# A change to a kernel

A Trainium2 kernel in raw Bass. Each change is traced through the code before it is run; then its result is given, and at the end why.

## The inputs

From the reference program:

~~~python
kernel_name = 'mk_perceiver_d2_seqx_r8_890e76'
~~~

The reference program's inputs, by name, type and shape:

~~~text
x: float32 [32, 64, 256]
ctx_512: float32 [32, 1601, 64]
L0_xattn_Wq: float32 [2048, 256]
L0_xattn_w_kc_q: float32 [16, 128, 192]
L0_xattn_w_kc_kv: float32 [16, 128, 64]
L0_xattn_W_qr: float32 [16, 192, 64]
L0_xattn_W_kr: float32 [16, 64, 64]
L0_xattn_Wo: float32 [256, 2048]
L0_attn_w_qkv: float32 [768, 256]
L0_attn_b_qkv: float32 [768]
L0_attn_w_out: float32 [256, 256]
L0_attn_b_out: float32 [256]
L0_ffn_Wr: float32 [16, 256]
L0_ffn_br: float32 [16]
L0_ffn_W1: float32 [1024, 256]
L0_ffn_W2: float32 [256, 1024]
L1_xattn_Wq: float32 [256, 256]
L1_xattn_Wkv_expand: float32 [512, 64]
L1_xattn_Wout: float32 [256, 256]
L1_attn_Wq: float32 [256, 2048]
L1_attn_bq: float32 [2048]
L1_attn_Wk: float32 [256, 128]
L1_attn_bk: float32 [128]
L1_attn_Wv: float32 [256, 128]
L1_attn_bv: float32 [128]
L1_attn_Wo: float32 [2048, 256]
L1_attn_bo: float32 [256]
L1_ffn_Wr: float32 [256, 8]
L1_ffn_We: float32 [8, 256, 256]
L1_ffn_be: float32 [8, 256]
~~~

## The kernel

This version passes the check below. Parts that the changes do not touch are left out, as marked.

~~~python
from contextlib import ExitStack
import concourse.bass as bass
from concourse import mybir
ALU = mybir.AluOpType
ACT = mybir.ActivationFunctionType
AX = mybir.AxisListType
F32 = mybir.dt.float32
F16 = mybir.dt.float16
I32 = mybir.dt.int32
P = 128
B, S, D = 32, 64, 256
L, DC = 1601, 64
H = 16
TOK = B * S
NT = TOK // P
KT = -(-L // P)
# ... lines 17 to 37 stand in the diff
SUMS_U, SPREAD_U, OUT_U = 7, 10, 15
SLOTS = [[(u, place) for u in range(FIRST_U[j], LAST_U + 1) for place in range(2) if place == 0 or u % 2 == 1] for j in range(2)]
def chunks_in(j, u, place):
    return [n for n in range(MAXES) if SLOTS[j][n * len(SLOTS[j]) // MAXES] == (u, place)]
# ... lines 42 to 44 left out
    def then(self, instruction, passed=None):
# ... lines 46 to 51 left out
def layernorm_rows(dve, steps, x_tiles, out_tiles, stats, mv, half_var, root, work, passed=None):
# ... lines 53 to 60 left out
    dve.tensor_scalar(half_var[:, 0:n], v, EPS, -0.5, ALU.add, ALU.mult)
    steps.then(dve.tensor_scalar(work[:, 0:n], v, EPS, None, ALU.add))
    steps.then(dve.tensor_scalar(root[:, 0:n].bitcast(I32), work[:, 0:n].bitcast(I32), 1, None, ALU.logical_shift_right))
    steps.then(dve.tensor_scalar(root[:, 0:n].bitcast(I32), root[:, 0:n].bitcast(I32), -1.0, float(0x5F3759DF), ALU.mult, ALU.add))
    for _ in range(3):
        steps.then(dve.tensor_tensor(work[:, 0:n], root[:, 0:n], root[:, 0:n], ALU.mult))
        steps.then(dve.tensor_tensor(work[:, 0:n], work[:, 0:n], half_var[:, 0:n], ALU.mult))
        steps.then(dve.scalar_tensor_tensor(out=root[:, 0:n], in0=work[:, 0:n], scalar=1.5, in1=root[:, 0:n], op0=ALU.add, op1=ALU.mult))
    for t in range(n):
        last = dve.tensor_scalar(out_tiles[t], x_tiles[t], mv[:, t, 0:1], root[:, t:t + 1], ALU.subtract, ALU.mult)
    return last
def part_one(nc, a, x_res, ident):
    with ExitStack() as ctx:
        def sb(name, shape, dt=F32):
            return ctx.enter_context(nc.sbuf_tensor(name, shape, dt))
# ... lines 76 to 82 stand in the diff
        sin = sb("sin", [P, KT, DC])
        raw = [sb(f"raw{j}", [P, KT, DC]) for j in range(2)]
        turned = sb("turned", [P, KT, DC])
        kv_pair = sb("kv_pair", [P, KT, 2, DC])
        kv = [sb(f"kv{j}", [P, KT, DC]) for j in range(2)]
        k_high = [sb(f"k_high{j}", [P, KEYS], F16) for j in range(2)]
        k_low = [sb(f"k_low{j}", [P, KEYS], F16) for j in range(2)]
        q_both = [sb(f"q_both{j}", [P, H, S], F16) for j in range(2)]
        q_shift = [sb(f"q_shift{j}", [P, H, S], F16) for j in range(2)]
        q_hi = sb("q_hi", [P, H // 2, P], F16)
# ... lines 93 to 110 stand in the diff
        rope_products = sem("rope_products")
        rope_done = sem("rope_done")
        const_made = sem("const_made")
        query_ready = sem("query_ready")
# ... lines 115 to 121 left out
        chunk_max = sem("chunk_max")
# ... lines 123 to 127 left out
        exp_done = sem("exp_done")
        value_done = sem("value_done")
        held_done = sem("held_done")
        sum_added = sem("sum_added")
        sum_ready = sem("sum_ready")
        inverted = sem("inverted")
        spread_ready = sem("spread_ready")
        doubled = sem("doubled")
        kv_filled = sem("kv_filled")
        norm_done = sem("norm_done")
        out_ready = sem("out_ready")
        x_added = sem("x_added")
        block = ctx.enter_context(nc.Block())
        def walk(engine, first, step):
            first()
            step(0, True, False)
            with engine.Fori(1, NT - 1) as i:
                step(i, False, False)
            step(NT - 1, False, True)
        @block.sync
        def _(sp):
# ... lines 149 to 151 left out
            sp.dma_start(pick[:, :, :], a["pick"]).then_inc(consts_in, 16)
            sp.dma_start(unpick[:, :, :], a["unpick"]).then_inc(consts_in, 16)
            for j in range(2):
                sp.dma_start(k_low[j][DC:P, :], a["k_rows"]).then_inc(consts_in, 16)
                sp.dma_start(q_shift[j][DC:P, :, :], a["q_rows"]).then_inc(consts_in, 16)
            def load(b, j):
                src = a["ctx"][bass.ds(b, 1), :, :].rearrange("a l d -> (a l) d")
                sp.dma_start(raw[j][0:FULL_P, :, :], src[0:FULL_P * KT, :].rearrange("(p t) d -> p t d", t=KT)).then_inc(keys_in[j], 16)
                sp.dma_start(raw[j][FULL_P:P, :, :], src[L - (P - FULL_P) * KT:L, :].rearrange("(p t) d -> p t d", t=KT)).then_inc(keys_in[j], 16)
# ... lines 161 to 163 left out
            def step(i, is_first, is_last):
# ... lines 165 to 167 left out
                        load(2 * i + j + 2, j)
            walk(sp, first, step)
        @block.gpsimd
        def _(pool):
# ... lines 172 to 193 stand in the diff
            def query_copy(tile):
                for piece in range(2):
                    act.wait_ge(query_ready, 2 * tile + piece + 1)
                    if not (isinstance(tile, int) and tile == 0):
                        act.wait_ge(stacked, 2 * tile)
                    act.activation(q_hi[:, 4 * piece:4 * piece + 4, :].rearrange("p a t -> p (a t)"), w_bank[piece][:, :], ACT.Copy).then_inc(query_high, 1)
            def key_copy(b, j, n):
                w = min(4 * P, KEYS - 512 * n)
                act.wait_ge(turned_ready, 4 * b + n + 1)
                act.activation(k_high[j][:, 512 * n:512 * n + w], w_bank[n % 2][:, 0:w], ACT.Copy).then_inc(key_high, 1)
            def double(b, j):
                act.wait_ge(rope_done, b + 1)
# ... lines 206 to 212 stand in the diff
                    act.wait_ge(shift_ready, 2 * b + c + 1)
                    act.activation(q_shift[j][DC:DC + 2, 8 * c:8 * c + 8, :].rearrange("p h s -> p (h s)"), w_bank[c][0:2, :], ACT.Copy).then_inc(shift_placed, 1)
            def first():
                act.wait_ge(consts_in, 16 * 9)
# ... lines 217 to 222 left out
            def step(i, is_first, is_last):
                for j in range(2):
                    b = 2 * i + j
                    ahead = not (is_last and j == 1)
# ... lines 227 to 243 stand in the diff
                            if u == 1:
                                fill_kv(b + 1, 1 - j, first_use=is_first and j == 0)
                            if u == 24:
# ... lines 247 to 257 stand in the diff
            def rope(b, j):
                dve.wait_ge(keys_in[j], 32 * ((b - j) // 2 + 1) if isinstance(b, int) else 16 * (b - j) + 32)
                if not (isinstance(b, int) and b == 0):
                    dve.wait_ge(turned_ready, 4 * b)
                    dve.wait_ge(kv_filled, b)
                dve.tensor_tensor(kv_pair[:, :, 0, :], raw[j][:, :, :], cos[:, :, :], ALU.mult).then_inc(rope_products, 1)
                dve.tensor_tensor(turned[:, :, 0:32], raw[j][:, :, 32:64], sin[:, :, 0:32], ALU.mult).then_inc(rope_products, 1)
                dve.tensor_tensor(turned[:, :, 32:64], raw[j][:, :, 0:32], sin[:, :, 32:64], ALU.mult).then_inc(rope_products, 1)
                dve.wait_ge(rope_products, 3 * b + 3)
                dve.tensor_tensor(kv_pair[:, :, 0, :], kv_pair[:, :, 0, :], turned[:, :, :], ALU.add).then_inc(rope_done, 1)
            def query_lows(tile):
                for piece in range(2):
# ... lines 270 to 272 left out
                    dve.tensor_tensor(lo, w_bank[piece][:, :], hi, ALU.subtract).then_inc(query_low, 1)
            def stack(b, j):
                if not (isinstance(b, int) and b < 2):
                    dve.wait_ge(score_ready, UNITS * (b - 1))
                dve.wait_ge(query_low, 2 * (b // 2) + 2 if isinstance(b, int) else b - j + 2)
                for e in range(2):
                    src = slice(DC * e, DC * e + DC)
                    dve.tensor_copy(q_both[j][0:DC, e::2, :], q_hi[src, :, S * j:S * j + S])
                    dve.tensor_copy(q_shift[j][0:DC, e::2, :], q_hi[src, :, S * j:S * j + S])
                    last = dve.tensor_copy(q_both[j][DC:P, e::2, :], q_lo[src, :, S * j:S * j + S])
                last.then_inc(stacked, 1)
            def key_lows(b, j):
                for n in range(4):
                    w = min(4 * P, KEYS - 512 * n)
                    dve.wait_ge(key_high, 4 * b + n + 1)
# ... lines 288 to 294 stand in the diff
                dve.wait_ge(max_steps, 2 * b + 1)
                dve.tensor_copy(neg_max2[:, :, 0], neg_max[:, :]).then_inc(max_steps, 1)
                dve.wait_ge(max_steps, 2 * b + 2)
                dve.tensor_tensor(neg_max2[:, :, 1], neg_max[:, :], neg_max2[:, :, 0], ALU.subtract).then_inc(shift_known, 1)
# ... lines 299 to 311 stand in the diff
                dve.tensor_tensor(xt, w_bank[0][:, 0:D], xt, ALU.add).then_inc(x_added, 1)
            def first():
                dve.memset(inv[:, :], 0.0).then_inc(const_made, 1)
                dve.wait_ge(consts_in, 16 * 9)
# ... lines 316 to 319 left out
                for n in range(MAXES):
# ... lines 321 to 323 left out
            def step(i, is_first, is_last):
                for j in range(2):
                    b = 2 * i + j
                    ahead = not (is_last and j == 1)
                    behind = not (is_first and j == 0)
# ... lines 329 to 332 left out
                        key_lows(b + 1, 1 - j)
                    for u in range(UNITS):
                        if ahead:
                            for n in chunks_in(j, u, 0) + chunks_in(j, u, 1):
# ... lines 337 to 344 stand in the diff
                        shift(b + 1)
                    if not is_last:
# ... lines 347 to 354 stand in the diff
            def queries(tile, after):
                for piece in range(2):
                    after(piece)
                    for pair in range(4):
                        for c in range(2):
                            h = 8 * piece + 2 * pair
                            last = pe.matmul(w_bank[piece][:, P * pair:P * pair + P],
                                             to_query[:, c, h:h + 2, :].rearrange("p h d -> p (h d)"),
                                             y_cols[:, c, bass.ds(tile * P, P)], start=(c == 0), stop=(c == 1))
                    last.then_inc(query_ready, 1)
            def turn_keys(b, j, n):
                for t in range(4 * n, min(4 * n + 4, KT)):
                    last = pe.transpose(w_bank[n % 2][:, P * (t % 4):P * (t % 4) + P],
# ... lines 368 to 379 stand in the diff
                for c in range(2):
                    for g in range(4 * c, 4 * c + 4):
# ... lines 382 to 416 stand in the diff
                queries(0, lambda piece: None)
                pe.wait_ge(doubled, 1)
                for n in range(4):
# ... lines 420 to 426 left out
                for n in range(MAXES):
# ... lines 428 to 431 left out
            def step(i, is_first, is_last):
                for j in range(2):
# ... lines 434 to 436 left out
                    behind = not (is_first and j == 0)
                    pe.wait_ge(shift_placed, 2 * b + 2)
                    for u in range(UNITS):
                        if not (is_first and j == 0 and u < 2):
                            pe.wait_ge(exp_done, UNITS * b + u - 1)
# ... lines 442 to 454 left out
                        if ahead:
                            for n in chunks_in(j, u, 0):
                                if n == 0:
                                    pe.wait_ge(stacked, nb + 1)
# ... lines 459 to 480 stand in the diff
                                    pe.wait_ge(key_high, 4 * nb + (CH * (n + 1) - 1) // 512 + 1)
                                chunk(nb, 1 - j, n)
                        if u == OUT_U and j == 0 and not is_first:
                            project(i - 1)
                        if ahead and u == 24:
# ... lines 486 to 500 stand in the diff
    with ExitStack() as ctx:
        def sb(name, shape, dt=F32):
            return ctx.enter_context(nc.sbuf_tensor(name, shape, dt))
        def sem(name):
            return ctx.enter_context(nc.semaphore(name))
        wq = sb("wq", [P, H, D])
# ... lines 507 to 513 stand in the diff
        y = sb("y", [P, 2, GT, D])
        stats = sb("stats", [P, GT, 6])
        mv = sb("mv", [P, GT, 2])
        half_var = sb("half_var", [P, GT])
        root = sb("root", [P, GT])
        work = sb("work", [P, GT])
        bank = [ctx.enter_context(nc.psum_tensor(f"fold_bank{k}", [P, 512], F32)) for k in range(8)]
        x_in = sem("x_in")
        weights_in = sem("weights_in")
# ... lines 523 to 525 left out
        rows_ready = sem("rows_ready")
        cols_ready = sem("cols_ready")
        cols_copied = sem("cols_copied")
        block = ctx.enter_context(nc.Block())
# ... lines 530 to 547 stand in the diff
                    pe.wait_ge(job_copied, n - FB + 1)
                return bank[n % FB]
            for c in range(2):
                for g in range(2):
                    out = begin()
                    for h in range(HG):
                        last = pe.matmul(out[0:96, DC * h:DC * h + DC], wqr[:, HG * g + h, 96 * c:96 * c + 96], wkr[:, HG * g + h, :], start=True, stop=True)
                    last.then_inc(job_ready, 1)
                    n += 1
            for g in range(2):
                out = begin()
                pe.wait_ge(job_copied, 4)
                for h in range(HG):
                    for c in range(2):
                        last = pe.matmul(out[:, DC * h:DC * h + DC], wkc[:, c, HG * g + h, :], qr_kr[:, c, HG * g + h, :], start=(c == 0), stop=(c == 1))
                last.then_inc(job_ready, 1)
                n += 1
            for c in range(2):
                for g in range(2):
                    out = begin()
                    pe.wait_ge(job_copied, 6)
                    for h in range(HG):
# ... lines 570 to 579 stand in the diff
            for g in range(NG):
                pe.wait_ge(rows_ready, g + 1)
                for c in range(2):
                    if g >= 2:
# ... lines 584 to 589 left out
        def _(act):
            for n, dst in enumerate(dests):
                act.wait_ge(job_ready, n + 1)
                src = bank[n % FB][0:dst.shape[0], :]
                act.activation(dst, src.rearrange("p (h d) -> p h d", d=dst.shape[-1]), ACT.Copy).then_inc(job_copied, 1)
            for g in range(NG):
                for c in range(2):
                    act.wait_ge(cols_ready, 2 * g + c + 1)
                    act.activation(y_cols[:, c, GTOK * g:GTOK * g + GTOK], bank[FB + (2 * g + c) % 4][:, :], ACT.Copy).then_inc(cols_copied, 1)
# ... lines 599 to 614 left out
HD = D // H
# ... lines 616 to 621 left out
def rank_below(dve, steps, logits, n, tri, diff, order, rank, keep, top):
    shape = [P, GT, n, n]
    flat = [t.rearrange("p t i j -> p (t i j)") for t in (diff, order)]
    steps.then(dve.tensor_tensor(diff, logits.unsqueeze(2).broadcast_to(shape), logits.unsqueeze(3).broadcast_to(shape), ALU.subtract))
    steps.then(dve.scalar_tensor_tensor(out=order.rearrange("p t i j -> p t (i j)"), in0=diff.rearrange("p t i j -> p t (i j)"), scalar=0.0,
                                        in1=tri.unsqueeze(1).broadcast_to([P, GT, n * n]), op0=ALU.is_equal, op1=ALU.mult))
    steps.then(dve.scalar_tensor_tensor(out=flat[1], in0=flat[0], scalar=0.0, in1=flat[1], op0=ALU.is_gt, op1=ALU.add))
    steps.then(dve.tensor_reduce(rank, order, AX.X, ALU.add))
    steps.then(dve.tensor_scalar(keep, rank, top - 0.5, None, ALU.is_lt))
def part_two(nc, a, out_dram, x_res, ident):
    with ExitStack() as ctx:
        def sb(name, shape, dt=F32):
            return ctx.enter_context(nc.sbuf_tensor(name, shape, dt))
        def sem(name):
            return ctx.enter_context(nc.semaphore(name))
# ... lines 637 to 643 left out
        x_wk = sb("x_wk", [DC, D])
        x_wv = sb("x_wv", [DC, D])
# ... lines 646 to 650 left out
        causal = sb("causal", [P, S])
# ... lines 652 to 658 left out
        bank = [ctx.enter_context(nc.psum_tensor(f"bank{k}", [P, 512], F32)) for k in range(8)]
# ... lines 660 to 688 left out
        ctx_first = sb("ctx_first", [DC, 2 * GT, 2, S])
        xq = sb("xq", [P, 2, GTOK])
        xk1 = sb("xk1", [P, GTOK])
        wide_k = [sb(f"wide_k{c}", [P, 2 * GT, HPC, S]) for c in range(2)]
        pair_v = sb("pair_v", [P, 2 * GT, HPC, PV])
        xs = [sb(f"xs{k}", [P, HPC, S]) for k in range(2)]
        xmax = sb("xmax", [P, 2, HPC])
        xp = [sb(f"xp{k}", [P, HPC * S]) for k in range(2)]
        xpt = [sb(f"xpt{k}", [P, 4, P]) for k in range(2)]
        xinv = sb("xinv", [P, GT, H])
# ... lines 699 to 732 left out
        spread_ready = sem("spread_ready")
# ... lines 734 to 769 left out
        block = ctx.enter_context(nc.Block())
# ... lines 771 to 792 left out
        def _(pool):
            with pool.Fori(0, NG) as g:
                def add_row(s, n):
# ... lines 796 to 798 left out
                    pool.tensor_tensor(rows, rows, att_row[s][:, :].unsqueeze(1).broadcast_to([P, GT, D]), ALU.add).then_inc(bias_added, 1)
                add_row(0, LN2 * g)
                pool.wait_ge(xk1_copied, g + 1)
                pool.tensor_tensor(wide_k[1][:, :, :, :], xk1[:, :].rearrange("p (b s) -> p b s", s=S).unsqueeze(2).broadcast_to([P, 2 * GT, HPC, S]),
                                   head_mask[:, :].unsqueeze(1).unsqueeze(3).broadcast_to([P, 2 * GT, HPC, S]), ALU.mult).then_inc(wide1_done, 1)
                for n in range(SM):
                    pool.wait_ge(xs_max, SM * g + n + 1)
                    pool.tensor_tensor(xs[n % 2][:, :, :], xs[n % 2][:, :, :], xmax[:, n % 2, :].unsqueeze(2).broadcast_to([P, HPC, S]), ALU.subtract).then_inc(xs_shifted, 1)
                add_row(1, LN2 * g + 3)
        @block.scalar
        def _(act):
            with act.Fori(0, NG) as g:
                def cols(n):
                    act.wait_ge(cols_ready, 2 * n + 1)
                    act.activation(yt[:, 0, :], bank[0][:, :], ACT.Copy).then_inc(cols_by_act, 1)
                def attention(s, n):
                    cols(LN2 * g + 3 * s)
                    lins = 4 - 2 * s
                    before = 6 * g + 4 * s
                    for c in range(lins):
                        act.wait_ge(lin_ready, before + c + 1)
                        act.activation(lin[:, c, :], bank[2 + c][:, :], ACT.Identity, bias=att_b[s][:, c:c + 1]).then_inc(lin_copied, 1)
                    act.wait_ge(att_steps, ATT_STEPS * n + 3)
                    for t in range(GT):
                        last = act.activation(att_p[:, t, :], masked[:, t, :], ACT.Exp, bias=att_shift[:, t:t + 1], scale=SCALE[s], accum_out=att_sum[:, t:t + 1])
                    last.then_inc(att_exp, 1)
                    act.wait_ge(att_turned, n + 1)
                    act.activation(att_pt[:, :], bank[1][:, :], ACT.Copy).then_inc(att_turned_copied, 1)
                attention(0, 2 * g)
                cols(LN2 * g + 1)
                for c in range(HC):
                    act.wait_ge(hidden_ready, HC * g + c + 1)
                    act.activation(hidden[:, c, :], bank[3 + c % 2][:, :], ACT.Gelu).then_inc(gelu_done, 1)
                    if c == 3:
                        act.wait_ge(keep_turned, g + 1)
                        act.activation(keep_t[:, :], bank[7][0:NB0, :], ACT.Copy).then_inc(keep_copied, 1)
                cols(LN2 * g + 2)
                for c in range(2):
                    act.wait_ge(xq_ready, 2 * g + c + 1)
                    act.activation(xq[:, c, :], bank[2 + c][:, :], ACT.Copy).then_inc(xq_copied, 1)
                act.wait_ge(xk_ready, 2 * g + 2)
                act.activation(xk1[:, :], bank[5][:, :], ACT.Copy).then_inc(xk1_copied, 1)
                for n in range(SM + 1):
                    if n < SM:
                        act.wait_ge(xs_shifted, SM * g + n + 1)
                        act.activation(xp[n % 2][:, :], xs[n % 2][:, :, :].rearrange("p h s -> p (h s)"), ACT.Exp, scale=float(HD) ** -0.5).then_inc(xp_done, 1)
                    if n >= 1:
                        act.wait_ge(xpt_ready, SM * g + n)
                        act.activation(xpt[(n - 1) % 2][:, :, :].rearrange("p a q -> p (a q)"), bank[4 + (n - 1) % 2][:, :], ACT.Copy).then_inc(xpt_copied, 1)
                act.wait_ge(xot_ready, 2 * g + 1)
                act.activation(xot[:, 0, :], bank[0][:, :], ACT.Copy).then_inc(xot_by_act, 1)
# ... lines 850 to 852 left out
                act.activation(gate[:, :, :], gate[:, :, :], ACT.Exp).then_inc(gate_exp, 1)
                act.wait_ge(gate_turned, g + 1)
                act.activation(gate_t[:, :], bank[7][0:NE, :], ACT.Copy).then_inc(gate_copied, 1)
        @block.vector
        def _(dve):
            with dve.Fori(0, NG) as g:
# ... lines 859 to 897 left out
                for c in range(HC):
                    dve.wait_ge(spread_ready, HC * g + c + 1)
                    dve.wait_ge(gelu_done, HC * g + c + 1)
                    dve.tensor_tensor(hidden[:, c, :], bank[5 + c % 2][:, :], hidden[:, c, :], ALU.mult).then_inc(hidden_masked, 1)
# ... lines 902 to 907 left out
                dve.tensor_tensor(wide_k[0][:, :, :, :], bank[4][:, :].rearrange("p (b s) -> p b s", s=S).unsqueeze(2).broadcast_to([P, 2 * GT, HPC, S]),
                                  head_mask[:, :].unsqueeze(1).unsqueeze(3).broadcast_to([P, 2 * GT, HPC, S]), ALU.mult).then_inc(wide0_done, 1)
# ... lines 910 to 915 left out
                def finish(t):
# ... lines 917 to 920 left out
                    for e in range(2):
                        last = dve.tensor_tensor(xo[:, t, :].rearrange("p (a e d) -> p a e d", e=2, d=HD)[:, :, e, :], pv[:, :, HD * e:HD * e + HD],
                                                 xinv[:, t, e::2].unsqueeze(2).broadcast_to([P, HPC, HD]), ALU.mult)
                    last.then_inc(xo_done, 1)
                for n in range(SM):
# ... lines 926 to 928 left out
                    dve.tensor_tensor(xs[n % 2][:, :, :], bank[2 + n % 2][:, :].rearrange("p (h s) -> p h s", s=S),
                                      causal[:, :].unsqueeze(1).broadcast_to([P, HPC, S]), ALU.add).then_inc(xs_masked, 1)
                    dve.wait_ge(xs_masked, SM * g + n + 1)
                    dve.tensor_reduce(xmax[:, n % 2, :], xs[n % 2][:, :, :], AX.X, ALU.max).then_inc(xs_max, 1)
# ... lines 933 to 938 left out
                for k in range(2):
                    dve.wait_ge(xout_ready, 2 * g + k + 1)
                    last = dve.tensor_tensor(x_tiles(g, 2 * k, 2), bank[2 + k][:, :], x_tiles(g, 2 * k, 2), ALU.add)
# ... lines 942 to 948 left out
                steps.then(dve.tensor_reduce(top[:, :], lg, AX.X, ALU.max))
                dve.tensor_tensor(gate[:, :, :], lg, top[:, :].unsqueeze(2).broadcast_to([P, GT, NE]), ALU.subtract).then_inc(gate_shifted, 1)
# ... lines 951 to 955 left out
                steps.then(dve.tensor_tensor(gate[:, :, :], gate[:, :, :], keep[:, :, 0:NE], ALU.mult))
                steps.then(dve.tensor_reduce(gsum[:, :], gate[:, :, :], AX.X, ALU.add))
                steps.then(dve.reciprocal(ginv[:, :], gsum[:, :]))
                steps.then(dve.tensor_tensor(gate[:, :, :], gate[:, :, :], ginv[:, :].unsqueeze(2).broadcast_to([P, GT, NE]), ALU.mult))
                for t in range(GT):
                    for e in range(NE):
# ... lines 962 to 966 left out
                        dve.scalar_tensor_tensor(out=x_tile(g, t), in0=bank[3 + e // 2][:, D * (e % 2):D * (e % 2) + D], scalar=gate[:, t, e:e + 1],
                                                 in1=x_tile(g, t), op0=ALU.mult, op1=ALU.add).then_inc(expert_added, 1)
                dve.wait_ge(expert_added, GT * NE * (g + 1))
                dve.wait_ge(gate_bias_ready, g + 1)
                for k in range(2):
                    last = dve.tensor_tensor(x_tiles(g, 2 * k, 2), bank[k][:, :], x_tiles(g, 2 * k, 2), ALU.add)
                last.then_inc(x_new, 1)
        @block.tensor
        def _(pe):
            with pe.Fori(0, NG) as g:
# ... lines 977 to 1039 left out
                for c in range(HC):
                    if c >= 2:
                        pe.wait_ge(hidden_masked, HC * g + c - 1)
                    pe.matmul(bank[5 + c % 2][:, :], spread[:, c, :], keep_t[:, :], start=True, stop=True).then_inc(spread_ready, 1)
# ... lines 1044 to 1065 left out
                for n in range(SM + 2):
                    if n < SM:
                        t, c = divmod(n, 2)
                        if n >= 2:
                            pe.wait_ge(xs_masked, SM * g + n - 1)
                        for b2 in range(2):
                            last = pe.matmul(bank[2 + n % 2][S * b2:S * b2 + S, :], xq[:, c, P * t + S * b2:P * t + S * b2 + S],
# ... lines 1073 to 1082 left out
                    if n >= 2:
                        m = n - 2
                        t, c = divmod(m, 2)
# ... lines 1086 to 1088 left out
                        for a2 in range(4):
                            pair = 4 * c + a2
                            for b2 in range(2):
                                last = pe.matmul(bank[6 + t % 2][S * b2:S * b2 + S, PV * pair:PV * pair + PV], xpt[m % 2][:, a2, S * b2:S * b2 + S],
# ... lines 1093 to 1129 left out
def fold_values(nc, a, bank, att_vo, att_row, loads):
    with ExitStack() as ctx:
        def sb(name, shape, dt=F32):
            return ctx.enter_context(nc.sbuf_tensor(name, shape, dt))
        def sem(name):
            return ctx.enter_context(nc.semaphore(name))
# ... lines 1136 to 1140 left out
        wo1 = sb("wo1", [P, H, D])
# ... lines 1142 to 1145 left out
        weights_in = sem("weights2_in")
# ... lines 1147 to 1150 left out
        block = ctx.enter_context(nc.Block())
# ... lines 1152 to 1154 left out
        def _(sp):
            for dst, name in own:
                sp.dma_start(dst, a[name]).then_inc(own_in, 16)
            for dst, name in loads:
                sp.dma_start(dst, a[name]).then_inc(weights_in, 16)
            sp.wait_ge(weights_in, 16 * len(loads))
# ... lines 1161 to 1176 left out
        def _(act):
            for s in range(2):
                act.wait_ge(joined, 2 * s + 1)
                act.activation(att_vo[s][:, :, :].rearrange("p k d -> p (k d)"), bank[2 * s][:, :], ACT.Copy).then_inc(joined_copied, 1)
        @block.vector
        def _(dve):
            dve.wait_ge(own_in, 16 * len(own))
            dve.tensor_reduce(wo1_sum[:, :], wo1[:, :, :].rearrange("p h d -> p d h"), AX.X, ALU.add).then_inc(heads_summed, 1)
            for s, bo in enumerate((bo0, bo1)):
                dve.wait_ge(joined, 2 * s + 2)
                dve.tensor_tensor(att_row[s][:, :], bank[2 * s + 1][:, 0:D], bo[:, :], ALU.add).then_inc(rows_made, 1)
def bass_perceiver_two_layers(nc, a, out):
    with ExitStack() as ctx:
        x_res = ctx.enter_context(nc.sbuf_tensor("x_res", [P, NT, D], F32))
        ident = ctx.enter_context(nc.sbuf_tensor("ident", [P, P], F32))
        part_one(nc, a, x_res, ident)
        part_two(nc, a, out, x_res, ident)
def _layouts(i):
    import numpy as np
    c = np.ascontiguousarray
    f = np.float32
    pos = np.concatenate([np.arange(FULL_P * KT).reshape(FULL_P, KT),
                          np.arange(L - (P - FULL_P) * KT, L).reshape(P - FULL_P, KT)])
    inv = (f(1.0) / (f(10000.0) ** (np.arange(0, DC, 2, dtype=f) / f(DC)))).astype(f)
    freqs = (pos[:, :, None].astype(f) * inv).astype(f)
    sin = np.repeat(np.sin(freqs), 2, axis=-1).astype(f)
    cos = np.repeat(np.cos(freqs), 2, axis=-1).astype(f)
    sin[:, :, :DC // 2] *= -1
    repeated = np.zeros((P, KT), bool)
    repeated[FULL_P:] = pos[FULL_P:] < FULL_P * KT
    k_rows = np.zeros((P - DC, KT, P), np.float16)
    k_rows[0:2] = 1
    k_rows[2] = np.where(repeated.T, -30000.0, 0.0)
    q_rows = np.zeros((P - DC, H, S), np.float16)
    q_rows[2] = 1
    out = {
# ... lines 1213 to 1219 stand in the diff
        "wqr": i["L0_xattn_W_qr"].transpose(2, 0, 1), "wkr": i["L0_xattn_W_kr"].transpose(2, 0, 1),
        "wkv": i["L0_xattn_w_kc_kv"].transpose(1, 0, 2),
        "wo": i["L0_xattn_Wo"].reshape(D, H, P).transpose(2, 1, 0),
    }
    tok = np.arange(P)
    tri = lambda n: np.broadcast_to((np.arange(n)[None, :] < np.arange(n)[:, None]).astype(f).reshape(1, n * n), (P, n * n))
    rows = lambda v: np.broadcast_to(v[None, :], (P, v.shape[0]))
    chunks = lambda w: w.reshape(2, P, -1).transpose(1, 0, 2)
    spread = np.zeros((NB0, HC, P), np.float16)
    spread[(np.arange(HF) // (HF // NB0)), np.arange(HF) // P, np.arange(HF) % P] = 1
    pair_v = np.zeros((P, 2 * GT, HPC, PV), f)
    pair_v[:S, :, :, 2 * HD] = 1
    pair_v[S:, :, :, 2 * HD + 1] = 1
    w_qkv, b_qkv = i["L0_attn_w_qkv"], i["L0_attn_b_qkv"]
    first = i["ctx_512"][:, :S, :].transpose(2, 0, 1)
    out |= {
        "att0_w": w_qkv[:2 * D].reshape(4, P, 2, P).transpose(3, 2, 0, 1), "att0_b": b_qkv[:2 * D].reshape(4, P).T,
        "att1_w": np.stack([i["L1_attn_Wv"], i["L1_attn_Wk"]]).reshape(2, 2, P, P).transpose(2, 1, 0, 3),
        "att1_b": np.stack([i["L1_attn_bv"], i["L1_attn_bk"]], axis=1),
        "wv0": w_qkv[2 * D:].reshape(2, P, D).transpose(1, 0, 2), "wo0": chunks(i["L0_attn_w_out"].T),
        "bv0": np.broadcast_to(b_qkv[2 * D:].reshape(2, P).T[:, :, None], (P, 2, P)), "bo0": rows(i["L0_attn_b_out"]),
        "wv1": i["L1_attn_Wv"].T, "wo1": i["L1_attn_Wo"].reshape(H, P, D).transpose(1, 0, 2),
        "bv1": np.broadcast_to(i["L1_attn_bv"][:, None], (P, P)), "bo1": rows(i["L1_attn_bo"]),
        "router0": chunks(i["L0_ffn_Wr"].T), "router0_b": rows(i["L0_ffn_br"]),
        "w1": chunks(i["L0_ffn_W1"].T), "w2": i["L0_ffn_W2"].T.reshape(HC, P, D).transpose(1, 0, 2),
        "x_wq": chunks(i["L1_xattn_Wq"].T), "x_wk": i["L1_xattn_Wkv_expand"][:D].T, "x_wv": i["L1_xattn_Wkv_expand"][D:].T,
        "x_wo": chunks(i["L1_xattn_Wout"].T),
        "router1": chunks(i["L1_ffn_Wr"]), "experts": i["L1_ffn_We"].reshape(NE, 2, P, D).transpose(2, 1, 0, 3), "expert_b": i["L1_ffn_be"],
        "block_mask": np.where((tok[:, None] // S) == (tok[None, :] // S), 0.0, -1e30).astype(f),
        "causal": np.where(np.arange(S)[None, :] <= (tok % S)[:, None], 0.0, -1e30).astype(f),
        "head_mask": ((tok[:, None] // HD) == np.arange(HPC)[None, :]).astype(f),
        "pair_mask": ((np.arange(D)[None, :] // HD % 2) == (tok[:, None] // S)).astype(f),
        "tri0": tri(NB0), "tri1": tri(NE), "spread": spread, "pair_v": pair_v,
        "ctx_first": np.stack([first, first], axis=2),
    }
    return {k: c(v) for k, v in out.items()}
def kernel(**inputs):
# ... lines 1257 to 1262 left out
    for name, v in _layouts({k: _np.asarray(v) for k, v in inputs.items()}).items():
        arrays[f"in_{name}"] = v
        args[name] = nc.dram_tensor(f"in_{name}", v.shape, _mybir.dt.from_np(v.dtype), kind="ExternalInput").ap()
# ... lines 1266 to 1268 left out
    return r.results[0]["out"].reshape(B, S, D)
~~~

## The check

Each version is built for the chip and then run in the instruction-level simulator with its race detector on. The run must end, and the outputs must be finite and agree with the reference within bounds. A version can fail by a data race, a semaphore race, a deadlock, NaN or inf, wrong values, a read of memory that it has not written, or a refusal by the build. The simulator fills memory that was never written with NaN and refuses most reads of bytes that still belong to an earlier tile.

## Change 1, to the kernel above

~~~diff
--- before.py
+++ after.py
@@ -17,21 +17,18 @@
 KEYS = KT * P
 FULL_P = L // KT
 QC = H * S
-PAIRS = 2 * (-(-KT // 2))
+HH = H // 2
 UNITS = 2 * KT
 CH = 416
 NCH = KEYS // CH
 QT = QC // P
 MAXES = QT * NCH
-RING = PAIRS // 2
+MR = 3
+RING = 7
 GT = 4
 NG = NT // GT
 GTOK = GT * P
 EPS = 1e-5
-def pair_of(u):
-    return divmod(u, 2) if u < UNITS - 2 else (PAIRS - 2 + u - (UNITS - 2), 0)
-def units_through(k):
-    return min(2 * k + 2, UNITS - 2) + max(0, k - (PAIRS - 3))
 FIRST_U = (5, 6)
 LAST_U = 22
 TURN_U = (1, 2)
@@ -76,7 +73,7 @@
         def sem(name):
             return ctx.enter_context(nc.semaphore(name))
         to_query = sb("to_query", [P, 2, H, DC])
-        to_out = sb("to_out", [P, H, D])
+        to_out = sb("to_out", [P, HH, D])
         y_cols = sb("y_cols", [P, 2, TOK])
         fold(nc, a, x_res, ident, to_query, to_out, y_cols)
         cos = sb("cos", [P, KT, DC])
@@ -93,18 +90,18 @@
         q_lo = sb("q_lo", [P, H // 2, P], F16)
         ident16 = sb("ident16", [P, P], F16)
         pick = sb("pick", [P, QT, QT])
-        unpick = sb("unpick", [P, QT, P])
+        unpick = sb("unpick", [P, QT // 2, P])
         maxes = sb("maxes", [P, QT, NCH])
         neg_max = sb("neg_max", [P, QT])
         neg_max2 = sb("neg_max2", [P, QT, 2], F16)
         probs = [sb(f"probs{r}", [P, 2, 512]) for r in range(RING)]
-        sums = [sb(f"sums{j}", [P, 2, 2, 512]) for j in range(2)]
-        held = sb("held", [P, 2, 512])
+        sums = [sb(f"sums{j}", [P, 2, 512]) for j in range(2)]
+        held = sb("held", [P, 512])
         inv = sb("inv", [P, P])
-        mixed = sb("mixed", [P, H, 2, S])
+        mixed = sb("mixed", [P, HH, 2, S])
         s_bank = [ctx.enter_context(nc.psum_tensor(f"s_bank{k}", [P, 512], F32)) for k in range(2)]
-        m_bank = [ctx.enter_context(nc.psum_tensor(f"m_bank{k}", [P, 512], F32)) for k in range(2)]
-        v_bank = [ctx.enter_context(nc.psum_tensor(f"v_bank{k}", [P, 512], F32)) for k in range(2)]
+        m_bank = [ctx.enter_context(nc.psum_tensor(f"m_bank{k}", [P, 512], F32)) for k in range(MR)]
+        v_bank = ctx.enter_context(nc.psum_tensor("v_bank", [P, 512], F32))
         w_bank = [ctx.enter_context(nc.psum_tensor(f"w_bank{k}", [P, 512], F32)) for k in range(2)]
         consts_in = sem("consts_in")
         keys_in = [sem(f"keys_in{j}") for j in range(2)]
@@ -172,22 +169,16 @@
             def step(i, is_first, is_last):
                 for j in range(2):
                     b = 2 * i + j
-                    done = PAIRS * b
-                    for k in range(2, PAIRS):
-                        tp, half = divmod(k, 2)
-                        pool.wait_ge(exp_done, UNITS * b + units_through(k))
-                        if tp == 1:
+                    for k in range(1, KT):
+                        pool.wait_ge(exp_done, UNITS * b + 2 * k + 2)
+                        if k == 1:
                             if not is_first:
                                 pool.wait_ge(sum_ready, b - 1)
-                            op = pool.tensor_tensor(sums[j][:, half, :, :], probs[half][:, :, :], probs[k % RING][:, :, :], ALU.add)
+                            before = probs[0]
                         else:
-                            pool.wait_ge(sum_added, done + k - 3)
-                            w = 2 if 2 * tp + 1 < KT else 1
-                            op = pool.tensor_tensor(sums[j][:, half, 0:w, :], sums[j][:, half, 0:w, :], probs[k % RING][:, 0:w, :], ALU.add)
-                        op.then_inc(sum_added, 1)
-                        if k >= PAIRS - 2:
-                            pool.wait_ge(sum_added, done + (PAIRS - 3 if half == 0 else PAIRS - 1))
-                            pool.tensor_tensor(sums[j][:, half, 0, :], sums[j][:, half, 0, :], sums[j][:, half, 1, :], ALU.add).then_inc(sum_added, 1)
+                            pool.wait_ge(sum_added, (KT - 1) * b + k - 1)
+                            before = sums[j]
+                        pool.tensor_tensor(sums[j][:, :, :], before[:, :, :], probs[k % RING][:, :, :], ALU.add).then_inc(sum_added, 1)
             walk(pool, lambda: None, step)
         @block.scalar
         def _(act):
@@ -206,7 +197,7 @@
                 act.activation(kv_pair[:, :, 1, :], kv_pair[:, :, 0, :], ACT.Copy).then_inc(doubled, 1)
             def fill_kv(b, j, first_use=False):
                 if not first_use:
-                    act.wait_ge(value_done, PAIRS * (b - 1))
+                    act.wait_ge(value_done, KT * (b - 1))
                 act.activation(kv[j][:, :, :], kv_pair[:, :, 0, :], ACT.Copy).then_inc(kv_filled, 1)
             def shift_copy(b, j):
                 for c in range(2):
@@ -227,17 +218,17 @@
                     if ahead:
                         double(b + 1, 1 - j)
                     for u in range(UNITS):
-                        k, t2 = pair_of(u)
+                        k, half = divmod(u, 2)
                         act.wait_ge(score_ready, UNITS * b + u + 1)
-                        if t2 == 0 and not (is_first and j == 0 and k < RING):
-                            act.wait_ge(value_done, PAIRS * b + k - RING + 1)
-                            kk = k - RING
-                            bb = b
-                            if kk < 0:
-                                kk, bb = kk + PAIRS, b - 1
-                            done = kk + 1 if kk < 2 else (kk if kk == PAIRS - 1 else kk - 1)
-                            act.wait_ge(sum_added, PAIRS * bb + done)
-                        act.activation(probs[k % RING][:, t2, :], s_bank[u % 2][:, :], ACT.Exp).then_inc(exp_done, 1)
+                        if half == 0 and not (is_first and j == 0 and k < RING):
+                            last = k - RING
+                            batch = b
+                            if last < 0:
+                                last = max(t for t in range(k, KT, RING))
+                                batch = b - 1
+                            act.wait_ge(value_done, KT * batch + last + 1)
+                            act.wait_ge(sum_added, (KT - 1) * batch + max(last, 1))
+                        act.activation(probs[k % RING][:, half, :], s_bank[u % 2][:, :], ACT.Exp).then_inc(exp_done, 1)
                         if ahead:
                             if j == 1 and u == 1:
                                 query_copy(i + 1)
@@ -247,11 +238,10 @@
                                 shift_copy(b + 1, 1 - j)
                             if 0 <= u - TURN_U[j] < 4:
                                 key_copy(b + 1, 1 - j, u - TURN_U[j])
-                    for half in range(2):
-                        act.wait_ge(value_done, PAIRS * (b + 1))
-                        if not (is_first and j == 0):
-                            act.wait_ge(norm_done, 2 * b)
-                        act.activation(held[:, half, :], v_bank[half][:, :], ACT.Copy).then_inc(held_done, 1)
+                    act.wait_ge(value_done, KT * (b + 1))
+                    if not (is_first and j == 0):
+                        act.wait_ge(norm_done, b)
+                    act.activation(held[:, :], v_bank[:, :], ACT.Copy).then_inc(held_done, 1)
             walk(act, first, step)
         @block.vector
         def _(dve):
@@ -288,7 +278,7 @@
                     dve.tensor_tensor(k_low[j][0:DC, 512 * n:512 * n + w], w_bank[n % 2][0:DC, 0:w], k_high[j][0:DC, 512 * n:512 * n + w], ALU.subtract).then_inc(key_low, 1)
             def chunk(b, n):
                 dve.wait_ge(chunk_ready, MAXES * b + n + 1)
-                dve.tensor_reduce(maxes[:, n // NCH, n % NCH:n % NCH + 1], m_bank[n % 2][:, 0:CH], AX.X, ALU.max).then_inc(chunk_max, 1)
+                dve.tensor_reduce(maxes[:, n // NCH, n % NCH:n % NCH + 1], m_bank[n % MR][:, 0:CH], AX.X, ALU.max).then_inc(chunk_max, 1)
             def shift(b):
                 dve.wait_ge(chunk_max, MAXES * (b + 1))
                 dve.tensor_reduce(neg_max[:, :], maxes[:, :, :], AX.X, ALU.max, negate=True).then_inc(max_steps, 1)
@@ -299,13 +289,13 @@
             def invert(b):
                 dve.wait_ge(sum_ready, b + 1)
                 dve.reciprocal(inv[0:QT, :], w_bank[0][0:QT, 0:P]).then_inc(inverted, 1)
-            def normalise(b, j, half, tile):
-                dve.wait_ge(spread_ready, 2 * b + half + 1)
-                dve.wait_ge(held_done, 2 * b + half + 1)
-                if j == 0 and not (isinstance(b, int) and b == 0) and half == 0:
+            def normalise(b, j, tile):
+                dve.wait_ge(spread_ready, b + 1)
+                dve.wait_ge(held_done, b + 1)
+                if j == 0 and not (isinstance(b, int) and b == 0):
                     dve.wait_ge(out_ready, tile)
-                dve.tensor_tensor(mixed[:, 8 * half:8 * half + 8, j, :], held[:, half, :].rearrange("p (h s) -> p h s", h=8),
-                                  w_bank[half][:, :].rearrange("p (h s) -> p h s", h=8), ALU.mult).then_inc(norm_done, 1)
+                dve.tensor_tensor(mixed[:, :, j, :], held[:, :].rearrange("p (h s) -> p h s", h=HH),
+                                  w_bank[1][:, :].rearrange("p (h s) -> p h s", h=HH), ALU.mult).then_inc(norm_done, 1)
             def add_out(tile):
                 dve.wait_ge(out_ready, tile + 1)
                 xt = x_res[:, bass.ds(tile, 1), :].rearrange("p a d -> p (a d)")
@@ -337,8 +327,8 @@
                                 chunk(b + 1, n)
                         if behind and u == SUMS_U:
                             invert(b - 1)
-                        if behind and u in (SPREAD_U, SPREAD_U + 1):
-                            normalise(b - 1, 1 - j, u - SPREAD_U, i)
+                        if behind and u == SPREAD_U:
+                            normalise(b - 1, 1 - j, i)
                         if u == OUT_U and j == 0 and not is_first:
                             add_out(i - 1)
                     if ahead:
@@ -347,8 +337,7 @@
                         rope(b + 2, j)
             walk(dve, first, step)
             invert(B - 1)
-            for half in range(2):
-                normalise(B - 1, 1, half, NT - 1)
+            normalise(B - 1, 1, NT - 1)
             add_out(NT - 1)
         @block.tensor
         def _(pe):
@@ -368,12 +357,12 @@
                                         kv_pair[:, t, :, :].rearrange("p a d -> p (a d)"), ident[:, :])
                 last.then_inc(turned_ready, 1)
             def chunk(b, j, n, first_batch=False):
-                if n >= 2:
-                    pe.wait_ge(chunk_max, MAXES * b + n - 1)
+                if n >= MR:
+                    pe.wait_ge(chunk_max, MAXES * b + n - MR + 1)
                 elif not first_batch:
-                    pe.wait_ge(chunk_max, MAXES * b + n - 1)
+                    pe.wait_ge(chunk_max, MAXES * b)
                 g, c = divmod(n, NCH)
-                pe.matmul(m_bank[n % 2][:, 0:CH], q_both[j][:, 2 * g:2 * g + 2, :].rearrange("p h s -> p (h s)"),
+                pe.matmul(m_bank[n % MR][:, 0:CH], q_both[j][:, 2 * g:2 * g + 2, :].rearrange("p h s -> p (h s)"),
                           k_high[j][:, CH * c:CH * c + CH], start=True, stop=True).then_inc(chunk_ready, 1)
             def shift_rows(b, j):
                 pe.wait_ge(shift_known, b + 1)
@@ -382,35 +371,30 @@
                         last = pe.matmul(w_bank[c][0:2, P * (g % 4):P * (g % 4) + P], neg_max2[:, g, :], ident16[:, :], start=True, stop=True)
                     last.then_inc(shift_ready, 1)
             def score(b, j, u):
-                k, t2 = pair_of(u)
-                tp, half = divmod(k, 2)
-                t = 2 * tp + t2
+                t, half = divmod(u, 2)
                 keys = slice(P * t, P * t + P)
                 cols = slice(8 * half, 8 * half + 8)
                 pe.matmul(s_bank[u % 2][:, :], k_high[j][:, keys], q_both[j][:, cols, :].rearrange("p h s -> p (h s)"), start=True, stop=False)
                 pe.matmul(s_bank[u % 2][:, :], k_low[j][:, keys], q_shift[j][:, cols, :].rearrange("p h s -> p (h s)"), start=False, stop=True).then_inc(score_ready, 1)
-            def values(b, j, k):
-                tp, half = divmod(k, 2)
-                for t2 in range(2):
-                    t = 2 * tp + t2
-                    if t < KT:
-                        last = pe.matmul(v_bank[half][DC * t2:DC * t2 + DC, :], kv[j][:, t, :], probs[k % RING][:, t2, :],
-                                         start=(tp == 0), stop=(t + 2 >= KT))
+            def values(b, j, t):
+                for half in range(2):
+                    last = pe.matmul(v_bank[DC * half:DC * half + DC, :], kv[j][:, t, :], probs[t % RING][:, half, :],
+                                     start=(t == 0), stop=(t == KT - 1))
                 last.then_inc(value_done, 1)
             def add_keys(b, j):
-                pe.wait_ge(sum_added, PAIRS * (b + 1))
+                pe.wait_ge(sum_added, (KT - 1) * (b + 1))
                 for g in range(QT):
-                    last = pe.matmul(w_bank[0][0:QT, 0:P], pick[:, g, :], sums[j][:, g // 4, 0, P * (g % 4):P * (g % 4) + P], start=(g == 0), stop=(g == QT - 1))
+                    last = pe.matmul(w_bank[0][0:QT, 0:P], pick[:, g, :], sums[j][:, g // 4, P * (g % 4):P * (g % 4) + P], start=(g == 0), stop=(g == QT - 1))
                 last.then_inc(sum_ready, 1)
-            def spread_inverse(b, half):
+            def spread_inverse(b):
                 pe.wait_ge(inverted, b + 1)
-                for g in range(4):
-                    last = pe.matmul(w_bank[half][:, P * g:P * g + P], unpick[:, 4 * half + g, :], inv[:, :], start=True, stop=True)
+                for g in range(QT // 2):
+                    last = pe.matmul(w_bank[1][:, P * g:P * g + P], unpick[:, g, :], inv[:, :], start=True, stop=True)
                 last.then_inc(spread_ready, 1)
             def project(tile):
-                pe.wait_ge(norm_done, 4 * tile + 4)
-                for h in range(H):
-                    last = pe.matmul(w_bank[0][:, 0:D], mixed[:, h, :, :].rearrange("p j s -> p (j s)"), to_out[:, h, :], start=(h == 0), stop=(h == H - 1))
+                pe.wait_ge(norm_done, 2 * tile + 2)
+                for h in range(HH):
+                    last = pe.matmul(w_bank[0][:, 0:D], mixed[:, h, :, :].rearrange("p j s -> p (j s)"), to_out[:, h, :], start=(h == 0), stop=(h == HH - 1))
                 last.then_inc(out_ready, 1)
             def first():
                 pe.wait_ge(consts_in, 16 * 9)
@@ -459,22 +443,22 @@
                                 if n < NCH:
                                     pe.wait_ge(key_high, 4 * nb + (CH * (n + 1) - 1) // 512 + 1)
                                 chunk(nb, 1 - j, n)
-                        k = pair_of(u)[0]
-                        if (u < UNITS - 2 and u % 2 == 1 and k >= 1) or u >= UNITS - 2:
-                            pe.wait_ge(exp_done, UNITS * b + units_through(k - 1))
-                            if k - 1 < 2 and behind:
-                                pe.wait_ge(held_done, 2 * b)
-                            if k - 1 == 0:
+                        t = u // 2
+                        if u % 2 == 1 and t >= 1:
+                            pe.wait_ge(exp_done, UNITS * b + 2 * t)
+                            if t == 1:
+                                if behind:
+                                    pe.wait_ge(held_done, b)
                                 pe.wait_ge(kv_filled, b + 1)
-                            values(b, j, k - 1)
+                            values(b, j, t - 1)
                         if behind and u == SUMS_U:
                             if ahead:
                                 pe.wait_ge(key_low, 4 * nb + 3)
                             add_keys(b - 1, 1 - j)
-                        if behind and u in (SPREAD_U, SPREAD_U + 1):
+                        if behind and u == SPREAD_U:
                             if ahead:
                                 pe.wait_ge(key_low, 4 * nb + 4)
-                            spread_inverse(b - 1, u - SPREAD_U)
+                            spread_inverse(b - 1)
                         if ahead:
                             for n in chunks_in(j, u, 1):
                                 if n < NCH:
@@ -486,15 +470,14 @@
                             if j == 0 and not is_first:
                                 pe.wait_ge(x_added, i)
                             elif behind:
-                                pe.wait_ge(norm_done, 2 * b)
+                                pe.wait_ge(norm_done, b)
                             shift_rows(nb, 1 - j)
                     pe.wait_ge(exp_done, UNITS * (b + 1))
-                    values(b, j, PAIRS - 1)
+                    values(b, j, KT - 1)
             walk(pe, first, step)
-            pe.wait_ge(norm_done, 2 * (B - 1))
+            pe.wait_ge(norm_done, B - 1)
             add_keys(B - 1, 1)
-            for half in range(2):
-                spread_inverse(B - 1, half)
+            spread_inverse(B - 1)
             project(NT - 1)
 def fold(nc, a, x_res, ident, to_query, to_out, y_cols):
     HG = 8
@@ -507,7 +490,7 @@
         wkc = sb("wkc", [96, 2, H, P])
         wqr = sb("wqr", [DC, H, 192])
         wkr = sb("wkr", [DC, H, DC])
-        wkv = sb("wkv", [P, H, 2, DC])
+        wkv = sb("wkv", [P, H, DC])
         wo = sb("wo", [P, H, D])
         qr_kr = sb("qr_kr", [96, 2, H, DC])
         kc_kr = sb("kc_kr", [P, H, DC])
@@ -530,18 +513,18 @@
         dests = [qr_kr[:, c, HG * g:HG * g + HG, :] for c in range(2) for g in range(2)]
         dests += [kc_kr[:, HG * g:HG * g + HG, :] for g in range(2)]
         dests += [to_query[:, c, HG * g:HG * g + HG, :] for c in range(2) for g in range(2)]
-        dests += [to_out[:, 2 * g:2 * g + 2, :] for g in range(HG)]
+        dests += [to_out[:, 2 * g:2 * g + 2, :] for g in range(HH // 2)]
         FB = 4
         @block.sync
         def _(sp):
             sp.dma_start(ident[:, :], a["ident"]).then_inc(x_in, 16)
             sp.dma_start(x_res[:, :, :], a["x"].rearrange("(t p) d -> p t d", p=P)).then_inc(x_in, 16)
             for dst, name in ((wqr[:, :, :], "wqr"), (wkr[:, :, :], "wkr"), (wkc[:, :, :, :], "wkc"), (wq[:, :, :], "wq"),
-                              (wkv[:, :, 0, :], "wkv"), (wkv[:, :, 1, :], "wkv"), (wo[:, :, :], "wo")):
+                              (wkv[:, :, :], "wkv"), (wo[:, :, :], "wo")):
                 sp.dma_start(dst, a[name]).then_inc(weights_in, 16)
         @block.tensor
         def _(pe):
-            pe.wait_ge(weights_in, 16 * 7)
+            pe.wait_ge(weights_in, 16 * 6)
             n = 0
             def begin():
                 if n >= FB:
@@ -570,10 +553,12 @@
                         last = pe.matmul(out[:, DC * h:DC * h + DC], wq[:, HG * g + h, P * c:P * c + P], kc_kr[:, HG * g + h, :], start=True, stop=True)
                     last.then_inc(job_ready, 1)
                     n += 1
-            for g in range(HG):
+            for g in range(HH // 2):
                 out = begin()
-                for h in range(2):
-                    last = pe.matmul(out[:, D * h:D * h + D], wkv[:, 2 * g + h, :, :].rearrange("p a d -> p (a d)"), wo[:, 2 * g + h, :], start=True, stop=True)
+                for h in range(2 * g, 2 * g + 2):
+                    for half in range(2):
+                        last = pe.matmul(out[DC * half:DC * half + DC, D * (h - 2 * g):D * (h - 2 * g) + D],
+                                         wkv[:, HH * half + h, :], wo[:, HH * half + h, :], start=True, stop=True)
                 last.then_inc(job_ready, 1)
                 n += 1
             pe.wait_ge(x_in, 32)
@@ -1213,7 +1198,7 @@
         "x": i["x"].reshape(TOK, D), "ctx": i["ctx_512"],
         "cos": cos, "sin": sin, "k_rows": k_rows.reshape(P - DC, KEYS), "q_rows": q_rows,
         "pick": np.broadcast_to(np.eye(QT, dtype=f)[None], (P, QT, QT)),
-        "unpick": np.concatenate([np.broadcast_to(np.eye(QT, dtype=f)[:, :, None], (QT, QT, P)), np.zeros((P - QT, QT, P), f)]),
+        "unpick": np.concatenate([np.repeat(np.eye(QT, dtype=f).reshape(QT, 2, QT // 2).transpose(0, 2, 1), DC, axis=2), np.zeros((P - QT, QT // 2, P), f)]),
         "ident": np.eye(P, dtype=f), "ident16": np.eye(P, dtype=np.float16),
         "wq": i["L0_xattn_Wq"].reshape(H, P, D).transpose(1, 0, 2),
         "wkc": i["L0_xattn_w_kc_q"].reshape(H, P, 2, 96).transpose(3, 2, 0, 1),
~~~

### Trace

1. Hunks in order.
   - Constants: `PAIRS`, `pair_of` and `units_through` go; `HH = 8`, `MR = 3` and `RING = 7` arrive.
   - SBUF: `to_out`, `unpick`, `sums`, `held` and `mixed` halve.
   - PSUM: `m_bank` becomes three banks, `v_bank` one.
   - Pool: one sum chain per batch.
   - ACT: `fill_kv`, the ring waits and a single held copy.
   - DVE: `chunk` modulo `MR`, and one `normalise` on `w_bank[1]`.
   - PE: `chunk`, `score`, `values`, `add_keys`, `spread_inverse`, `project` and the tail.
   - fold: `wkv` loses its copy, six loads, four `to_out` jobs.
   - Host: the `unpick` layout.

2. Sizes. L=1601 gives KT=13, KEYS=1664, UNITS=26, NCH=4, QT=8 and MAXES=32. The old PAIRS was 14, so the old ring was also 7 and `probs` does not grow. Every other changed SBUF tensor shrinks. PSUM is 2+3+1+2 = 8 banks, exactly the eight that exist. fold's eight banks belong to its own with-block, which has ended by then. Space closes.

3. Unit order. `t, half = divmod(u, 2)` is used in `score`, and `k, half = divmod(u, 2)` in ACT. Unit 0 is tile 0 half 0, unit 1 is tile 0 half 1, and unit 25 is tile 12 half 1. Score columns are heads 8*half to 8*half+7, written to `probs[t % 7][:, half, :]`. Both sides agree.

4. Can ACT overwrite a ring slot still in use? k=7 gives last=0, waiting on `value_done` 13b+1 and `sum_added` 12b+max(0,1)=12b+1. Pool's k=1 op reads both `probs[0]` and `probs[1]` and is the first increment, so slots 0 and 1 (k=8: last=1, also 12b+1) are covered. k=12 gives last=5: values 13b+6, sums 12b+5. For the next batch, k=0 takes max(0,7)=7, k=5 takes max(5,12)=12, and k=6 takes 6, since range(6,13,7) holds only 6. With batch b-1, k=5 waits for value 13(b-1)+13 and sum 12(b-1)+12. All match the last user of the slot. The skip covers only batch 0 with k<7, when slots are fresh. The half=1 write follows the same ACT wait.

5. Pool. k=1 waits for `exp_done` 26b+4, meaning tiles 0 and 1 in both halves. k=12 waits for 26b+26. From k=2 it waits for `sum_added` 12b+k-1, its own previous op. Twelve increments per batch fit `(KT - 1) * (b + 1)`. Is `sums[j]` reused early? k=1 of batch b waits for `sum_ready` b-1, which is add_keys(b-2), the last reader of that j. Batches 0 and 1 are the first uses and need no wait.

6. values. PE at u=3 (t=1) waits for exp 26b+2, `held_done` b and `kv_filled` b+1, then runs tile 0. u=25 runs tile 11 on exp 26b+24. After the loop tile 12 waits for 26(b+1). That is 13 increments. Two groups are open at once in one bank: half 0 on partitions 0-63, half 1 on 64-127. Does half 1's `start` clear half 0's bits? The Trainium skill's PSUM page limits the clear to the bank times the written 32-partition quadrants, and these are disjoint. Output is 512 fp32, one bank. ACT reads `v_bank` after value 13(b+1), and the next batch's first write waits for `held_done` b+1, so no bank collision arises.

7. `held` and `kv`. The copy for batch b waits for `norm_done` b, that is normalise(b-1), the reader of the old contents. `normalise(b)` waits for `held_done` b+1. fill_kv called with b+1 waits for 13b, all values of batch b-1, which used the same `kv`.

8. `chunk`. n>=3 waits for 32b+n-2, exactly chunk n-3 in the same bank. n=3 waits for one, n=31 for 29. n=0,1,2 wait for 32b, all earlier batches, which matters because 32 is not a multiple of 3. DVE reads `m_bank[n % MR]` after `chunk_ready` 32b+n+1. The first-batch calls are in lines left out; three empty banks permit their first three writes.

9. `w_bank[1]`, now written at u=10 instead of 11. The last key transpose there is n=3. `key_low` 4nb+4 marks DVE's read, and that read waited for ACT's `key_high`. In the last batch, with no `ahead`, `shift_placed` 2b+2 at batch start closes the previous ACT read. The reader normalise(b-1) brings `norm_done` to b. Next writers: shift_rows at u=24 waits for `norm_done` b, or for `x_added` i, which DVE issues after that normalise in its FIFO.
   `w_bank[0]`: add_keys at u=7 waits for `key_low` 4nb+3. project at u=15 waits for 2(i-1)+2=2i, and normalise(2i-1) follows invert on DVE. shift_rows then waits for `x_added` i.

10. `inv`. invert(b-1) overwrites it after normalise(b-2), which waited for spread_ready b-1, so the PE reader has completed. One increment per batch matches `spread_ready, b + 1`.

11. `mixed`. `normalise` with j=0 at tile i waits for `out_ready` i, which is project(i-1), the last reader. The j=1 write comes later on DVE. The tail runs norm_done 31, add_keys(31), spread, project(15) on norm_done 32. DVE issues invert, normalise, then add_out on out_ready 16. Counts close.

12. Deadlock cycle? ACT at the end of batch b needs normalise(b-1), which DVE runs at u=10 of b. That needs spread at PE u=10, which needs invert at u=7, which needs add_keys at PE u=7 and sums 12b. The sums need only batch b-1 exps and sum_ready b-2. PE's u=3 wait on `held_done` b needs values of b-1, already issued, and normalise(b-2). DVE at u=7 wants place-1 chunks, which PE issues after add_keys without needing invert. No cycle.

13. Numbers. `unpick[p, g, 64*half+d]` is eye[p, 4*half+g], so the spread gives partition half `half`, column block g, the inverse of query group 4*half+g. That is the column order of `v_bank`: 128 queries per group, two heads. `pick` reads `sums[j][:, g // 4, ...]` with the same grouping. In project, partition (half, d) of `mixed[:, h]` meets `to_out[:, h]`. fold fills rows 64*half from heads 8*half+h in both `wkv` and `wo`. The sum over eight h with K=128 covers all sixteen heads. Key tiles are no longer split by parity, so the duplicated `wkv` is not needed.

14. fold counts. Loads are wqr, wkr, wkc, wq, wkv and wo: six, matching `16 * 6`. Jobs are 4+2+4+4=14, and dests 4+2+4+4=14. A job holds two `h` of 256 columns, 512 in all. Output at partition 64 with M=64 is a legal column tile. The early `job_copied` waits 4 and 6 keep their order. Lines 584 to 589 and 599 to 614 are left out, so an old count there cannot be excluded.

15. Weighing. No fault appears in printed lines. The riskiest new access is the ring reuse across the batch boundary, where 13 tiles do not divide by 7; `last = max(t for t in range(k, KT, RING))` closes it. Next comes the earlier write of `w_bank[1]`, closed by `pe.wait_ge(key_low, 4 * nb + 4)`. The forecast is a pass, with the residual risk in unseen lines.

Verdict before the run: it passes the check (chance of passing: 92 in 100).

### Result

The version passed the check.

## Why change 1 passed

A near version failed with a data race:

~~~text
RaceCondition: Single-core race (core 0)
WRITE(probs0) without proper synchronization with prior op READ(probs0) which is Pool instruction #12, but this WRITE is only synchronized with Pool instructions through #11.
Prior Instruction I-534 :  PL TensorTensor wait:S[sum_added]>=6 out=[dt.float32@sums0_set:[[1024, 128], [1, 1024]]] in=[dt.float32@sums0_set:[[1024, 128], [1, 1024]], dt.float32@probs0_set:[[1024, 128], [1, 1024]]] op=AluOpType.add  update:S[sum_added]++1
[cut]
~~~

From that version to this one:

~~~diff
--- before.py
+++ after.py
@@ -222,10 +222,11 @@
                         act.wait_ge(score_ready, UNITS * b + u + 1)
                         if half == 0 and not (is_first and j == 0 and k < RING):
-                            act.wait_ge(value_done, KT * b + k - RING + 1)
-                            kk = k - RING
-                            bb = b
-                            if kk < 0:
-                                kk, bb = kk + KT, b - 1
-                            act.wait_ge(sum_added, (KT - 1) * bb + max(kk, 1))
+                            last = k - RING
+                            batch = b
+                            if last < 0:
+                                last = max(t for t in range(k, KT, RING))
+                                batch = b - 1
+                            act.wait_ge(value_done, KT * batch + last + 1)
+                            act.wait_ge(sum_added, (KT - 1) * batch + max(last, 1))
                         act.activation(probs[k % RING][:, half, :], s_bank[u % 2][:, :], ACT.Exp).then_inc(exp_done, 1)
                         if ahead:
~~~

The easiest place to break is reuse of a `probs` slot across a batch. With `KT` = 13 and `RING` = 7, slots 0 to 5 are used twice per batch: slot 0 by tiles 0 and 7, slot 5 by tiles 5 and 12. Slot 6 is used only by tile 6. The code sets the rule: the wait must cover the last tile in the slot, which `last = max(t for t in range(k, KT, RING))` finds.

The near version used `kk + KT`, so k = 0 gave 6, a tile of another slot. In batch 1 it waited for `sum_added` 6 and `value_done` 7. Pool's add for tile 7 waits for `sum_added` 6 and makes 7, and tile 7's values make `value_done` 8.

The message names that add: it waits for `S[sum_added]>=6` and reads `probs0`, while the write is synchronized one Pool instruction short. The values 6 and `probs0` place it in batch 0, tile 7. The new lines wait for 7 and 8. For k = 1 to 5 the old formula was also one tile short; for k = 6 it waited for 12 where 6 suffices. A race in those slots was not reported in the lines printed.

The chip was not run.

The trace in hindsight. The forecast was right. Step 4 decided it: it computed `k=0 takes max(0,7)=7`, `k=5` 12 and `k=6` 6, and matched each to the slot's last user. The recount agrees. Step 14 left open whether an old count hid in left-out lines, and step 8 relied on left-out first-batch calls; the pass settles both for the simulator. The quadrant argument of step 6 rests on the Trainium skill's PSUM page, and the pass agrees with it. No step named a second fault.

To carry over. When a ring is indexed by tile number modulo its length and restarts each batch, check that the wait for a reused slot names the last tile of the previous batch in that same slot, since subtracting the ring length and adding the tile count picks another slot when the length does not divide the count.
